# A change to a kernel

A Trainium2 kernel in raw Bass. Each change is traced through the code before it is run; then its result is given, and at the end why.

## The inputs

From the reference program:

~~~python
kernel_name = 'mk_conv_preact_d2_conv_nchw256_r2_5adcac'
_drawn_inputs = setup_inputs
def setup_inputs(seed: int=0):
    np.random.seed(seed)
    _w = jnp.asarray
    def _rec_inputs():
        import jax
        import jax.numpy as jnp
        _gk = jax.random.key(seed)
        x = -0.0003929 + 0.9999 * jax.random.normal(jax.random.fold_in(_gk, 1), (16, 128, 32, 32), jnp.float32)
        return x
    x = _rec_inputs()
    def _L0_conv_setup():
        import jax, jax.numpy as jnp
        import numpy as np
        from jax import lax
        BN_EPS = 1e-05
        key = jax.random.key(seed)
        ks = jax.random.split(key, 4)
        B, C1, H, W = (16, 128, 32, 32)
        E, C2, K = (4, 128, 3)
        x = jax.random.normal(ks[0], (B, C1, H, W), dtype=jnp.float32)
        w_route = jax.random.normal(ks[1], (E, C1), dtype=jnp.float32) * 0.02
        b_route = jnp.zeros((E,), dtype=jnp.float32)
        w_experts = jax.random.normal(ks[2], (E, C2, C1, K, K), dtype=jnp.float32) * 0.02
        bn_gamma = jnp.ones((C2,), dtype=jnp.float32)
        bn_beta = jnp.zeros((C2,), dtype=jnp.float32)
        bn_mean = jnp.zeros((C2,), dtype=jnp.float32)
        bn_var = jnp.ones((C2,), dtype=jnp.float32)
        return {'x': x, 'w_route': w_route, 'b_route': b_route, 'w_experts': w_experts, 'bn_gamma': bn_gamma, 'bn_beta': bn_beta, 'bn_mean': bn_mean, 'bn_var': bn_var}
    _L0_conv_all = _L0_conv_setup()
    _L0_conv_in = {k: v for k, v in _L0_conv_all.items() if k in ('w_route', 'b_route', 'w_experts', 'bn_gamma', 'bn_beta', 'bn_mean', 'bn_var')}
    del _L0_conv_all
    def _L1_conv_setup():
        import jax, jax.numpy as jnp
        import numpy as np
        key = jax.random.key(seed)
        kx, kw = jax.random.split(key)
        x = jax.random.normal(kx, (32, 128, 56, 56), dtype=jnp.float32)
        W = jax.random.normal(kw, (128, 128, 3, 3), dtype=jnp.float32)
        return {'x': x, 'W': W}
    _L1_conv_all = _L1_conv_setup()
    _L1_conv_in = {k: v for k, v in _L1_conv_all.items() if k in ('W',)}
    del _L1_conv_all
    return {'x': x, 'L0_conv_w_route': _L0_conv_in['w_route'], 'L0_conv_b_route': _L0_conv_in['b_route'], 'L0_conv_w_experts': _L0_conv_in['w_experts'], 'L0_conv_bn_gamma': _L0_conv_in['bn_gamma'], 'L0_conv_bn_beta': _L0_conv_in['bn_beta'], 'L0_conv_bn_mean': _L0_conv_in['bn_mean'], 'L0_conv_bn_var': _L0_conv_in['bn_var'], 'L1_conv_W': _L1_conv_in['W']}
def setup_inputs(seed=0):
    import zlib
    import numpy as np
    out = dict(_drawn_inputs(seed))
    spreads = {'L0_conv_b_route': (0.0, 0.381),
     'L0_conv_bn_gamma': (1.0, 0.2),
     'L0_conv_bn_beta': (0.0, 0.1),
     'L0_conv_bn_mean': (0.0, 0.1),
     'L0_conv_bn_var': (1.0, 0.2)}
    factors = {'L0_conv_w_route': 52.774}
    for name, (base, spread) in spreads.items():
        noise = np.random.default_rng([zlib.crc32(name.encode()), seed]).standard_normal(out[name].shape)
        drawn = base * np.exp(spread * noise) if base else spread * noise
        out[name] = jnp.asarray(drawn.astype(out[name].dtype))
    for name, factor in factors.items():
        out[name] = (out[name] * factor).astype(out[name].dtype)
    return out
~~~

## The kernel

This version passes the check below. Parts that the changes do not touch are left out, as marked.

~~~python
from contextlib import ExitStack
import numpy as np
import concourse.bass as bass
from concourse import mybir
F32 = mybir.dt.float32
F16 = mybir.dt.float16
I32 = mybir.dt.int32
ALU = mybir.AluOpType
ACT = mybir.ActivationFunctionType
B, C, H, W = 16, 128, 32, 32
E, K = 4, 3
HW = H * W
GSIZE = 4
PH = H + 2
KCO = K * C
BANK = 512
GN_EPS = 1e-5
BN_EPS = 1e-5
ACT_SCALE = 256.0
ROOT_HW = 32.0
TILES, TROWS = H // 4, 4
POINTS = 6
M1, M2, P1, P2, P0, PINF = range(POINTS)
INVERSE_SCALE = -1.0 / 6.0
# ... lines 25 to 42 stand in the diff
            return ctx.enter_context(nc.sbuf_tensor(name, shape, dt))
        def psum(name, shape):
            return ctx.enter_context(nc.psum_tensor(name, shape, F32))
        def sem(name):
# ... lines 47 to 56 stand in the diff
        minus = sb("minus", [C, BANK])
        sums = sb("sums", [C, TILES, 2, W])
        diffs = sb("diffs", [C, TILES, 2, W])
# ... lines 60 to 65 left out
        ws_raw = sb("ws_raw", [C, K * KCO])
        ws = sb("ws", [C, K * KCO], F16)
        prm = sb("prm", [C, P_COLS])
# ... lines 69 to 77 stand in the diff
        bn_mscale = sb("bn_mscale", [C, 1])
        bn_shift = sb("bn_shift", [C, 1])
        bn_direct = sb("bn_direct", [C, 1])
# ... lines 81 to 93 stand in the diff
        ysum = sb("ysum", [C, B])
        zr = sb("zr", [C, B])
        pooled = sb("pooled", [C, B, E])
        th = sb("th", [C, B, E])
        route = sb("route", [C, B, E])
        pb = psum("pb", [C, TILES, 2, W])
        pa = psum("pa", [C, TILES, 2, W])
        pe_ = psum("pe_", [C, TILES, 2, W])
# ... lines 102 to 109 stand in the diff
        zeroed = sem("zeroed")
        gdist_ready = sem("gdist_ready")
        gge_ready = sem("gge_ready")
        gmat_ready = sem("gmat_ready")
        bn_ve_ready = sem("bn_ve_ready")
        bn_rs_ready = sem("bn_rs_ready")
# ... lines 116 to 133 stand in the diff
        th_ready = sem("th_ready")
        route_ready = sem("route_ready")
        xn_ready = sem("xn_ready")
        mix_first = sem("mix_first")
        mixed = sem("mixed")
# ... lines 139 to 142 left out
        v_ready = sem("v_ready")
        direct_ready = sem("direct_ready")
        m_ready = sem("m_ready")
# ... lines 146 to 161 left out
        ND = 1
# ... lines 163 to 168 stand in the diff
            return ap.rearrange("p t k w -> p (t k w)")
        def wait(eng, s, n):
            if n > 0:
                eng.wait_ge(s, n)
# ... lines 173 to 181 stand in the diff
            return (IN if c < LAG else MID), (2 if c < B else 1)
        def small_bank(c):
            return pc[:, c - 1, :] if c in (1, 2) else ps[:]
        def gnm(c, a, b):
            return small_bank(c)[:, 2 * c + a:2 * c + b]
        def gvar(c, a, b):
            return small_bank(c)[:, 64 + 2 * c + a:64 + 2 * c + b]
# ... lines 189 to 194 left out
        def wait_h(eng, i):
            if i == B - 1:
                eng.wait_ge(h_ready, h_before(i) + 2)
            elif i in DVE_RESIDUAL:
                eng.wait_ge(h_ready, h_before(i) + 1)
            else:
# ... lines 201 to 207 stand in the diff
                return ((BANK, BANK + BANK // 2), (0, BANK), (BANK + BANK // 2, HW))
            return ((0, BANK), (BANK, HW))
        def conv_psum(first, last):
# ... lines 211 to 218 left out
        def _(sp):
            def load(i):
# ... lines 221 to 228 stand in the diff
            load_row(G0, 0)
            load_row(G2, 2)
            load(2)
            load(3)
            sp.dma_start(ws_raw[:], ws_v).then_inc(ws_loaded, 16)
            for i in range(4, B):
                sp.wait_ge(x_loaded[i - 3], 16)
# ... lines 236 to 249 left out
        def _(pool):
            g = nc.gpsimd
            def power(c):
                a, b = cols(c)
                pool.wait_ge(ve_ready, c + 1)
                g.tensor_tensor(rstd[:, c, a:b], ve[:, c, a:b], nhalf[:, a:b], ALU.pow).then_inc(rstd_ready, 1)
            def residual(i):
                pool.wait_ge(silu_ready, silus(i))
                g.dma_start(img(i), flat3(y[i % 2][:]), accum_op=ALU.add).then_inc(added[i % 2], 16)
            def add_output(i):
                pool.wait_ge(h_stored[i], 16)
                pool.wait_ge(evacuated, i + 1)
# ... lines 262 to 270 stand in the diff
            g.tensor_tensor(bn_rs[:], bn_ve[:], nhalf[:, 0:1], ALU.pow).then_inc(bn_rs_ready, 1)
            for c in range(LAG):
# ... lines 273 to 283 left out
        def _(pe):
# ... lines 285 to 288 left out
            def group_means(c):
                a, b = cols(c)
                if b > IN:
                    pe.wait_ge(nm_in_ready, c + 1)
# ... lines 293 to 328 stand in the diff
                    c0, c1 = reach(kx, 0, W, W)
                    mm = mm_(bank[:, :, j, c0:c1], weights[:, kx * C:(kx + 1) * C],
                             V[t % 2][:, :, k, c0 + kx - 1:c1 + kx - 1], start=(n == 0), stop=(n == K - 1))
                return mm
# ... lines 333 to 340 left out
            def plus_points(t):
# ... lines 342 to 344 left out
                for j, k in enumerate((P1, P2)):
                    pe.wait_ge(kernel_ready, 4 * r + k + 1)
                    mm = point(t, pa, j, k, UM[t % 2][:, k, :])
                mm.then_inc(m_ready, 1)
            def end_points(t):
                r = rank(t)
# ... lines 351 to 357 stand in the diff
                r0, r1 = reach(ky, first // W, last // W, H)
                c0, c1 = reach(kx, 0, W, W)
                rows = conv_psum(first, last).rearrange("p (h w) -> p h w", w=W)
                mm = mm_(rows[:, r0 - first // W:r1 - first // W, c0:c1], ws[:, tap * C:(tap + 1) * C],
# ... lines 362 to 372 left out
            def sign_conv_last():
                i = B - 1
                one, two, three = out_parts(i)
                for part, (first, last) in ((0, two), (0, one), (1, one), (1, two), (0, three), (1, three)):
# ... lines 377 to 384 left out
                    if part == 0 and (first, last) == three:
                        pe.wait_ge(sums_ready, 2 * (B - ND))
                    for tap in TAP_ORDER:
                        product(i, part, tap, first, last)
            pe.wait_ge(zeroed, 2)
            warm(WARM[0])
# ... lines 391 to 423 stand in the diff
                    sign_conv_last()
# ... lines 425 to 437 stand in the diff
            activation = nc.scalar.activation
            def mean_in(i):
                act.wait_ge(x_loaded[i], 16)
                wait(act, nm_in_ready, i)
                activation(junk["mean"][:], img(i), ACT.Identity, scale=-1.0 / (HW * ROOT_HW),
                           accum_out=nm[:, i, IN:IN + 1]).then_inc(nm_in_ready, 1)
            def var_in(i):
                act.wait_ge(nm_in_ready, i + 1)
                wait(act, var_in_ready, i)
                activation(junk["var"][:], img(i), ACT.Square, bias=nm[:, i, IN:IN + 1], scale=1.0 / ROOT_HW,
                           accum_out=var[:, i, IN:IN + 1]).then_inc(var_in_ready, 1)
# ... lines 449 to 453 left out
            def var_mid(i):
                c = i + LAG
                wait_h(act, i)
                act.wait_ge(nm_mid_ready, i + 1)
                wait(act, var_mid_ready, i)
                activation(junk["mid"][:], img(i), ACT.Square, bias=nm[:, c, MID:MID + 1], scale=1.0 / ROOT_HW,
                           accum_out=var[:, c, MID:MID + 1]).then_inc(var_mid_ready, 1)
# ... lines 461 to 478 stand in the diff
                act.wait_ge(logits_ready, i + 1)
                activation(th[:, i, :], logits(i), ACT.Tanh, scale=0.5).then_inc(th_ready, 1)
                act.wait_ge(th_ready, i + 1)
# ... lines 482 to 499 stand in the diff
            def copy_minus(t):
                r = rank(t)
                act.wait_ge(m_ready, 3 * r + 1)
                wait(act, sums_ready, 2 * r)
                activation(minus[:], flat3(pb[:]), ACT.Copy).then_inc(minus_ready, 1)
            def silu(i):
# ... lines 506 to 511 left out
                elif i < B - 1:
                    act.wait_ge(y_ready, 4 * (rank(i) + 1))
                    activation(flat3(y[i % 2][:]), flat3(y[i % 2][:]), ACT.Silu, bias=bn_shift[:, 0:1],
                               scale=bn_tiles[:, 0:1], accum_out=ysum[:, i:i + 1]).then_inc(silu_ready, 1)
                else:
                    for half in range(2):
                        act.wait_ge(y_ready, 4 * rank(i) + 4 + 2 * half)
                        part = flat3(y[i % 2][:, half * (TILES // 2):(half + 1) * (TILES // 2), :, :])
                        activation(part, part, ACT.Silu, bias=bn_shift[:, 0:1], scale=bn_tiles[:, 0:1]) \
# ... lines 521 to 527 stand in the diff
                    activation(hi[i % 2][:, first:last, :], img(i).rearrange("p (h w) -> p h w", h=H)[:, first:last, :],
                               ACT.Identity, bias=nbias[:, c, MID:MID + 1], scale=rstd[:, c, MID:MID + 1]) \
                        .then_inc(hi_ready, 1)
            def split_hn(i):
                c = i + LAG
                wait(act, lo_ready, i)
                activation(hn[:], img(i), ACT.Identity, bias=nbias[:, c, MID:MID + 1],
                           scale=rstd[:, c, MID:MID + 1]).then_inc(hn_ready, 1)
            def evacuate(i):
                act.wait_ge(conv_ready, 2 * (i + 1))
# ... lines 538 to 596 stand in the diff
        def _(dve):
# ... lines 598 to 616 stand in the diff
                v.tensor_tensor(bn_full[:], bn_rs[:], prm[:, P_GAMMA:P_GAMMA + 1], ALU.mult).then_inc(bn_ready, 1)
                dve.wait_ge(bn_ready, 1)
                v.tensor_tensor(bn_mscale[:], bn_full[:], prm[:, P_MEAN:P_MEAN + 1], ALU.mult).then_inc(bn_ready, 1)
                v.tensor_scalar(bn_direct[:], bn_full[:], 1.0 / ACT_SCALE, None, ALU.mult).then_inc(bn_ready, 1)
                v.tensor_scalar(bn_tiles[:], bn_full[:], INVERSE_SCALE / ACT_SCALE, None, ALU.mult) \
                 .then_inc(bn_ready, 1)
# ... lines 623 to 665 stand in the diff
                if e == 1:
# ... lines 667 to 678 stand in the diff
                                       op0=ALU.mult, op1=ALU.add).then_inc(even_ready, 1)
# ... lines 680 to 686 stand in the diff
                 .then_inc(kernel_ready, 1)
                dve.wait_ge(even_ready, 2 * r + 2)
                v.scalar_tensor_tensor(out=um[:, first + 1, :], in0=u[:, G1, :], scalar=2.0 * sign,
                                       in1=even[:, 1, :], op0=ALU.mult, op1=ALU.add).then_inc(kernel_ready, 1)
# ... lines 691 to 700 stand in the diff
            def transform(i):
                if i < ND or i >= B:
# ... lines 703 to 717 left out
            def inverse_sums(t):
                r = rank(t)
                dve.wait_ge(minus_ready, r + 1)
                dve.wait_ge(m_ready, 3 * r + 2)
                v.tensor_tensor(flat3(sums[:]), flat3(pa[:]), minus[:], ALU.add).then_inc(sums_ready, 1)
                v.tensor_tensor(flat3(diffs[:]), flat3(pa[:]), minus[:], ALU.subtract).then_inc(sums_ready, 1)
# ... lines 724 to 739 left out
            def inverse_outer(t):
                r, yt = rank(t), y[t % 2]
                dve.wait_ge(outer_ready, 2 * r + 2)
                dve.wait_ge(m_ready, 3 * r + 3)
                for a, b in ((0, TILES // 2), (TILES // 2, TILES)) if t == B - 1 else ((0, TILES),):
                    for k, row, scale in ((0, 0, K_ZERO), (1, 3, K_INF)):
                        v.scalar_tensor_tensor(out=yt[:, a:b, row, :], in0=pe_[:, a:b, k, :], scalar=scale,
                                               in1=outer[:, a:b, k, :], op0=ALU.mult, op1=ALU.add) \
                         .then_inc(y_ready, 1)
            def residual(i):
                dve.wait_ge(silu_ready, silus(i))
                v.tensor_tensor(img(i), flat3(y[i % 2][:]), img(i), ALU.add).then_inc(h_ready, 1)
            def residual_last():
                i = B - 1
                for half in range(2):
                    dve.wait_ge(silu_ready, i + 1 + half)
                    part = img(i)[:, half * BANK:(half + 1) * BANK]
                    rows = flat3(y[i % 2][:, half * (TILES // 2):(half + 1) * (TILES // 2), :, :])
# ... lines 758 to 764 stand in the diff
                dve.wait_ge(hi_ready, i + 1 + (i == B - 1))
                if i >= 2:
                    dve.wait_ge(conv_ready, 2 * (i - 1))
                v.tensor_tensor(flat(lo[i % 2][:]), hn[:], flat(hi[i % 2][:]), ALU.subtract).then_inc(lo_ready, 1)
            def output_part(i, n):
                first, last = out_parts(i)[n]
                dve.wait_ge(conv_ready, 2 * i + 1 + n)
                part = img(i)[:, first:last]
# ... lines 773 to 856 stand in the diff
    from concourse.bass_utils import run_bass_kernel_spmd
# ... lines 858 to 872 left out
~~~

## The check

Each version is built for the chip and then run in the instruction-level simulator with its race detector on. The run must end, and the outputs must be finite and agree with the reference within bounds. A version can fail by a data race, a semaphore race, a deadlock, NaN or inf, wrong values, a read of memory that it has not written, or a refusal by the build. The simulator fills memory that was never written with NaN and refuses most reads of bytes that still belong to an earlier tile.

## Change 1, to the kernel above

~~~diff
--- before.py
+++ after.py
@@ -25,18 +25,21 @@
 K_ZERO, K_INF = -1.5, -6.0
 G0, G2, G1 = 0, 1, 2
 KX_ORDER = (1, 0, 2)
+DIRECT_PARTS = ((G1, (1,)), (G1, (0, 2)), (G0, (0, 1, 2)), (G2, (0, 1, 2)))
 TAP_ORDER = (4, 3, 5, 1, 0, 2, 7, 6, 8)
 MID, IN = 0, 1
 LAG = 3
 CHAINS = B + LAG
 LATE = 2
-WARM = (9, 4)
+RING = 3
+QUARTERS = 4
+WARM = (7, 3)
 P_GAMMA, P_BETA, P_MEAN, P_VAR, P_WROUTE, P_BROUTE, P_COLS = 0, 1, 2, 3, 4, 8, 12
 def build(nc, x, w_experts, w_sign, params, out):
     x_v = x.rearrange("b c h w -> b c (h w)")
     out_v = out.rearrange("b c h w -> b c (h w)")
     we_v = w_experts.rearrange("p k e x o -> p k e (x o)")
-    x_halves = x.rearrange("b c (s h) w -> b s c (h w)", s=2)
+    x_quarters = x.rearrange("b c (s h) w -> b s c (h w)", s=QUARTERS)
     ws_v = w_sign.rearrange("p y x o -> p (y x o)")
     with ExitStack() as ctx:
         def sb(name, shape, dt=F32):
@@ -47,10 +50,10 @@
             return ctx.enter_context(nc.semaphore(name))
         X = sb("X", [C, B * HW])
         we = sb("we", [C, E, K, KCO])
-        U = [sb(f"U{p}", [C, K, KCO]) for p in range(2)]
+        U = [sb(f"U{p}", [C, K, KCO]) for p in range(RING)]
         UM = [sb(f"UM{p}", [C, 4, KCO]) for p in range(2)]
         even = sb("even", [C, 2, KCO])
-        xn = [sb(f"xn{p}", [C, PH, W]) for p in range(2)]
+        xn = [sb(f"xn{p}", [C, PH, W]) for p in range(RING)]
         e_rows = sb("e_rows", [C, TILES, TROWS, W])
         f_rows = sb("f_rows", [C, TILES, 2, W])
         V = [sb(f"V{p}", [C, TILES, POINTS, W]) for p in range(2)]
@@ -69,9 +72,10 @@
         ones = sb("ones", [C, C])
         gdist = sb("gdist", [C, C], I32)
         gge = sb("gge", [C, C])
+        gsum = sb("gsum", [C, C])
         gmat = sb("gmat", [C, C])
-        gmat_hw = sb("gmat_hw", [C, C])
         nhalf = sb("nhalf", [C, 2])
+        epsilon = sb("epsilon", [C, 1])
         bn_ve = sb("bn_ve", [C, 1])
         bn_rs = sb("bn_rs", [C, 1])
         bn_full = sb("bn_full", [C, 1])
@@ -81,13 +85,15 @@
         bn_tiles = sb("bn_tiles", [C, 1])
         bshare = sb("bshare", [C, E])
         wroute = sb("wroute", [C, E])
-        halves = {i: sb(f"halves{i}", [C, 2, 6]) for i in (0, 1, B - 1)}
+        parts = {i: sb(f"parts{i}", [C, n, 6]) for i, n in ((0, QUARTERS), (1, 2), (B - 1, 2))}
         agg = {i: sb(f"agg{i}", [C, 2]) for i in (0, 1, B - 1)}
         junk = {n: sb(f"junk_{n}", [C, HW]) for n in ("mean", "var", "mid")}
         warm_out = sb("warm_out", [C, 1])
         nm = sb("nm", [C, CHAINS, 2])
         var = sb("var", [C, CHAINS, 2])
+        dev = sb("dev", [C, B])
         dev2 = sb("dev2", [C, CHAINS, 2])
+        spread = sb("spread", [C, CHAINS, 2])
         ve = sb("ve", [C, CHAINS, 2])
         rstd = sb("rstd", [C, CHAINS, 2])
         nbias = sb("nbias", [C, CHAINS, 2])
@@ -102,8 +108,8 @@
         pc = psum("pc", [C, 2, BANK])
         pd = psum("pd", [C, 2, BANK])
         ps = psum("ps", [C, BANK])
-        x_half_loaded = sem("x_half_loaded")
-        x_loaded = [sem(f"x_loaded{i}") for i in range(B)]
+        x_quarter_loaded = [sem(f"x_quarter_loaded{q}") for q in range(QUARTERS)]
+        x_loaded = {i: sem(f"x_loaded{i}") for i in range(1, B)}
         we_loaded = [sem(f"we_loaded{g}") for g in range(K)]
         ws_loaded = sem("ws_loaded")
         prm_loaded = sem("prm_loaded")
@@ -116,18 +122,21 @@
         bn_ready = sem("bn_ready")
         route_prm_ready = sem("route_prm_ready")
         ws_ready = sem("ws_ready")
-        halves_ready = sem("halves_ready")
+        parts_ready = sem("parts_ready")
         agg_ready = sem("agg_ready")
         nm_in_ready = sem("nm_in_ready")
         nm_mid_ready = sem("nm_mid_ready")
         var_in_ready = sem("var_in_ready")
         var_mid_ready = sem("var_mid_ready")
         gnm_ready = sem("gnm_ready")
+        dev_ready = sem("dev_ready")
         dev2_ready = sem("dev2_ready")
+        spread_ready = sem("spread_ready")
         gvar_ready = sem("gvar_ready")
         ve_ready = sem("ve_ready")
         rstd_ready = sem("rstd_ready")
-        nbias_ready = sem("nbias_ready")
+        nbias_mid_ready = sem("nbias_mid_ready")
+        nbias_in_ready = sem("nbias_in_ready")
         zr_ready = sem("zr_ready")
         pooled_ready = sem("pooled_ready")
         logits_ready = sem("logits_ready")
@@ -163,6 +172,9 @@
         DVE_RESIDUAL = (0, B - 2, B - 1)
         def img(i):
             return X[:, i * HW:(i + 1) * HW]
+        def quarter(q):
+            n = HW // QUARTERS
+            return img(0)[:, q * n:(q + 1) * n]
         def flat(ap):
             return ap.rearrange("p a b -> p (a b)")
         def flat3(ap):
@@ -173,9 +185,13 @@
         def rank(t):
             return max(t - ND, 0)
         def mixes_before(t):
-            return K * (E - 1) * min(t, ND) + (E - 1) * rank(t)
+            return len(DIRECT_PARTS) * (E - 1) * min(t, ND) + (E - 1) * rank(t)
         def firsts_before(t):
-            return K * min(t, ND) + rank(t)
+            return len(DIRECT_PARTS) * min(t, ND) + rank(t)
+        def kernel_part(u, part):
+            g, taps = DIRECT_PARTS[part]
+            row = u[:, g, :].rearrange("p (k n) -> p k n", k=K)
+            return row[:, taps[0]:taps[-1] + 1:max(taps[-1] - taps[0], 2) if len(taps) == 2 else 1, :]
         def direct_bank(i):
             return (pc, pd)[i + 2 - ND]
         def cols(c):
@@ -201,7 +217,7 @@
                 eng.wait_ge(added[i % 2], 16 * (dma_added_before(i) + 1))
         def silus(i):
             return i + 1 + (i == B - 1)
-        def dev2s(c):
+        def columns_to(c):
             return sum(cols(k)[1] - cols(k)[0] for k in range(c + 1))
         def out_parts(i):
             if i == B - 1:
@@ -221,8 +237,8 @@
                 sp.dma_start(img(i), x_v[i, :, :]).then_inc(x_loaded[i], 16)
             def load_row(slot, row):
                 sp.dma_start(we[:, :, slot, :], we_v[:, row, :, :]).then_inc(we_loaded[slot], 16)
-            sp.dma_start(img(0)[:, 0:BANK], x_halves[0, 0, :, :]).then_inc(x_half_loaded, 16)
-            sp.dma_start(img(0)[:, BANK:HW], x_halves[0, 1, :, :]).then_inc(x_loaded[0], 16)
+            for q in (0, 2):
+                sp.dma_start(quarter(q), x_quarters[0, q, :, :]).then_inc(x_quarter_loaded[q], 16)
             sp.dma_start(prm[:], params).then_inc(prm_loaded, 16)
             load(1)
             load_row(G1, 1)
@@ -262,9 +278,10 @@
                 g.dma_start(out_v[i, :, :], ev[i % 2][:], accum_op=ALU.add).then_inc(out_added[i % 2], 16)
             g.memset(nhalf[:], -0.5).then_inc(zeroed, 1)
             g.memset(ones[:], 1.0).then_inc(zeroed, 1)
+            g.memset(epsilon[:], GN_EPS / ACT_SCALE ** 2).then_inc(zeroed, 1)
             g.iota(gdist[:], [[GSIZE, C // GSIZE], [0, GSIZE]], base=0, channel_multiplier=-1) \
              .then_inc(gdist_ready, 1)
-            for p in range(2):
+            for p in range(RING):
                 g.memset(xn[p][:, 0:PH:PH - 1, :], 0.0).then_inc(zeroed, 1)
             pool.wait_ge(zeroed, 1)
             pool.wait_ge(bn_ve_ready, 1)
@@ -293,36 +310,33 @@
                 if a == MID:
                     pe.wait_ge(nm_mid_ready, c - LAG + 1)
                 if c > 2:
-                    last = 1 if c == 3 else c
-                    pe.wait_ge(nbias_ready, last)
-                    pe.wait_ge(zr_ready, min(last, B))
-                    pe.wait_ge(th_ready, min(last, B))
-                mm_(gnm(c, a, b), gmat[:], nm[:, c, a:b], start=True, stop=True).then_inc(gnm_ready, 1)
+                    wait(pe, nbias_mid_ready, c - LAG)
+                    pe.wait_ge(nbias_in_ready, min(c, B))
+                    pe.wait_ge(dev_ready, min(c, B))
+                    pe.wait_ge(th_ready, min(c, B))
+                mm_(gnm(c, a, b), gsum[:], nm[:, c, a:b], start=True, stop=True).then_inc(gnm_ready, 1)
             def group_vars(c):
                 a, b = cols(c)
-                if b > IN:
-                    pe.wait_ge(var_in_ready, c + 1)
-                if a == MID:
-                    pe.wait_ge(var_mid_ready, c - LAG + 1)
-                pe.wait_ge(dev2_ready, dev2s(c))
-                mm_(gvar(c, a, b), gmat[:], var[:, c, a:b], start=True, stop=False)
-                mm_(gvar(c, a, b), gmat_hw[:], dev2[:, c, a:b], start=False, stop=True).then_inc(gvar_ready, 1)
+                pe.wait_ge(spread_ready, columns_to(c))
+                mm_(gvar(c, a, b), gmat[:], spread[:, c, a:b], start=True, stop=True).then_inc(gvar_ready, 1)
             def route_logits(i):
                 pe.wait_ge(pooled_ready, i + 1)
                 mm_(logits(i), ones[:], pooled[:, i, :], start=True, stop=True).then_inc(logits_ready, 1)
-            def direct_part(i, n, half):
-                slot, ky = ((G1, 1), (G0, 0), (G2, 2))[n]
-                pe.wait_ge(xn_ready, 1 if i == n == half == 0 else i + 2)
-                pe.wait_ge(mixed, mixes_before(i) + (E - 1) * (n + 1))
+            def direct_part(i, part, half):
+                slot, taps = DIRECT_PARTS[part]
+                ky = {G0: 0, G1: 1, G2: 2}[slot]
+                last = part == len(DIRECT_PARTS) - 1
+                pe.wait_ge(xn_ready, 1 if i == part == half == 0 else i + 2)
+                pe.wait_ge(mixed, mixes_before(i) + (E - 1) * (part + 1))
                 r0, r1 = reach(ky, half * (H // 2), (half + 1) * (H // 2), H)
                 rows = direct_bank(i)[:, half, :].rearrange("p (h w) -> p h w", w=W)
-                for kx in KX_ORDER:
+                for kx in taps:
                     c0, c1 = reach(kx, 0, W, W)
                     mm = mm_(rows[:, r0 - half * (H // 2):r1 - half * (H // 2), c0:c1],
-                             U[i % 2][:, slot, kx * C:(kx + 1) * C],
-                             xn[i % 2][:, r0 + ky:r1 + ky, c0 + kx - 1:c1 + kx - 1],
-                             start=(n == 0 and kx == KX_ORDER[0]), stop=(n == K - 1 and kx == KX_ORDER[-1]))
-                if n == K - 1:
+                             U[i % RING][:, slot, kx * C:(kx + 1) * C],
+                             xn[i % RING][:, r0 + ky:r1 + ky, c0 + kx - 1:c1 + kx - 1],
+                             start=(part == 0), stop=(last and kx == taps[-1]))
+                if last:
                     mm.then_inc(direct_ready, 1)
             def point(t, bank, j, k, weights):
                 for n, kx in enumerate(KX_ORDER):
@@ -351,7 +365,7 @@
                 pe.wait_ge(v_ready, 5 * r + 5)
                 wait(pe, y_ready, 4 * r)
                 for j, (k, slot) in enumerate(((P0, G0), (PINF, G2))):
-                    mm = point(t, pe_, j, k, U[t % 2][:, slot, :])
+                    mm = point(t, pe_, j, k, U[t % RING][:, slot, :])
                 mm.then_inc(m_ready, 1)
             def product(i, part, tap, first, last):
                 ky, kx = tap // K, tap % K
@@ -391,33 +405,34 @@
             pe.wait_ge(gmat_ready, 2)
             group_means(0)
             group_vars(0)
+            route_logits(0)
             group_means(1)
             group_vars(1)
-            route_logits(0)
-            route_logits(1)
             warm(WARM[1])
             direct_part(0, 0, 0)
             direct_part(0, 0, 1)
             direct_part(0, 1, 0)
+            route_logits(1)
+            direct_part(0, 1, 1)
+            direct_part(0, 2, 0)
             group_means(2)
-            direct_part(0, 1, 1)
+            direct_part(0, 2, 1)
             group_vars(2)
-            direct_part(0, 2, 0)
+            direct_part(0, 3, 0)
             route_logits(2)
-            direct_part(0, 2, 1)
+            direct_part(0, 3, 1)
             for t in range(1, B + 1):
+                c = t + LAG - 1
                 if t < B:
                     minus_points(t)
                     if t == 1:
-                        group_means(t + LAG - 1)
+                        group_means(c)
                     else:
-                        group_vars(t + LAG - 1)
+                        group_vars(c)
                     plus_points(t)
                     if t == 1:
-                        group_vars(t + LAG - 1)
+                        group_vars(c)
                     end_points(t)
-                    if t + LAG - 1 < B:
-                        route_logits(t + LAG - 1)
                 if t == 1:
                     pe.wait_ge(ws_ready, 1)
                 if t == B:
@@ -425,13 +440,15 @@
                 else:
                     sign_half(t - 1, 0, 0)
                     sign_half(t - 1, 0, 1)
+                    if c < B:
+                        route_logits(c)
                     if t == B - 1:
-                        group_means(t + LAG)
+                        group_means(c + 1)
                     sign_half(t - 1, 1, 0)
                     if t < B - 1:
-                        group_means(t + LAG)
+                        group_means(c + 1)
                     else:
-                        group_vars(t + LAG)
+                        group_vars(c + 1)
                     sign_half(t - 1, 1, 1)
         @block.scalar
         def _(act):
@@ -461,18 +478,44 @@
             def deviations(c):
                 a, b = cols(c)
                 act.wait_ge(gnm_ready, c + 1)
+                if b > IN:
+                    act.wait_ge(nm_in_ready, c + 1)
+                    act.wait_ge(var_in_ready, c + 1)
+                if a == MID:
+                    act.wait_ge(nm_mid_ready, c - LAG + 1)
+                    act.wait_ge(var_mid_ready, c - LAG + 1)
                 for k in range(a, b):
                     activation(dev2[:, c, k:k + 1], gnm(c, k, k + 1), ACT.Square, bias=nm[:, c, k:k + 1],
-                               scale=-1.0).then_inc(dev2_ready, 1)
+                               scale=-1.0 / ROOT_HW).then_inc(dev2_ready, 1)
+                if b > IN:
+                    activation(dev[:, c:c + 1], gnm(c, IN, IN + 1), ACT.Identity, bias=nm[:, c, IN:IN + 1],
+                               scale=-1.0 / ROOT_HW).then_inc(dev_ready, 1)
+                for k in range(a, b):
+                    act.wait_ge(dev2_ready, columns_to(c) - (b - 1 - k))
+                    activation(spread[:, c, k:k + 1], dev2[:, c, k:k + 1], ACT.Identity, bias=var[:, c, k:k + 1],
+                               scale=float(HW)).then_inc(spread_ready, 1)
+            def variance(c):
+                a, b = cols(c)
+                act.wait_ge(gvar_ready, c + 1)
+                activation(ve[:, c, a:b], gvar(c, a, b), ACT.Identity, bias=epsilon[:, 0:1],
+                           scale=1.0 / ACT_SCALE ** 2).then_inc(ve_ready, 1)
+            def bias(c, k):
+                act.wait_ge(rstd_ready, c + 1)
+                activation(nbias[:, c, k:k + 1], gnm(c, k, k + 1), ACT.Copy,
+                           scale=rstd[:, c, k:k + 1]).then_inc((nbias_mid_ready, nbias_in_ready)[k], 1)
+            def pooled_plane(i):
+                act.wait_ge(dev_ready, i + 1)
+                activation(zr[:, i:i + 1], dev[:, i:i + 1], ACT.Copy, scale=rstd[:, i, IN:IN + 1]) \
+                    .then_inc(zr_ready, 1)
             def normalise(i):
-                act.wait_ge(nbias_ready, i + 1)
-                if i - 2 >= ND:
-                    act.wait_ge(v_ready, 5 * (rank(i - 2) + 1))
-                elif i - 2 >= 0:
-                    act.wait_ge(direct_ready, 2 * (i - 1))
+                act.wait_ge(nbias_in_ready, i + 1)
+                if i - RING >= ND:
+                    act.wait_ge(v_ready, 5 * (rank(i - RING) + 1))
+                elif i - RING >= 0:
+                    act.wait_ge(direct_ready, 2 * (i - RING + 1))
                 normalise_rows(i, 0, H)
             def normalise_rows(i, first, last):
-                activation(xn[i % 2][:, 1 + first:1 + last, :],
+                activation(xn[i % RING][:, 1 + first:1 + last, :],
                            img(i).rearrange("p (h w) -> p h w", h=H)[:, first:last, :], ACT.Identity,
                            bias=nbias[:, i, IN:IN + 1], scale=rstd[:, i, IN:IN + 1]).then_inc(xn_ready, 1)
             def routing(i):
@@ -482,18 +525,19 @@
                 activation(route[:, i, :], th[:, i, :], ACT.Copy, bias=0.5, scale=0.5).then_inc(route_ready, 1)
             def mix(i):
                 act.wait_ge(route_ready, i + 1)
-                if i - 2 >= ND:
-                    act.wait_ge(m_ready, 3 * (rank(i - 2) + 1))
-                elif i - 2 >= 0:
-                    act.wait_ge(direct_ready, 2 * (i - 1))
+                if i - RING >= ND:
+                    act.wait_ge(m_ready, 3 * (rank(i - RING) + 1))
+                elif i - RING >= 0:
+                    act.wait_ge(direct_ready, 2 * (i - RING + 1))
                 for g in range(K):
                     act.wait_ge(we_loaded[g], 16)
-                activation(flat(U[i % 2][:]), flat(we[:, 0, :, :]), ACT.Copy,
+                activation(flat(U[i % RING][:]), flat(we[:, 0, :, :]), ACT.Copy,
                            scale=route[:, i, 0:1]).then_inc(mix_first, 1)
-            def mix_first_row(i, g):
+            def mix_first_part(i, part):
                 act.wait_ge(route_ready, i + 1)
-                act.wait_ge(we_loaded[g], 16)
-                activation(U[i % 2][:, g, :], we[:, 0, g, :], ACT.Copy, scale=route[:, i, 0:1]).then_inc(mix_first, 1)
+                act.wait_ge(we_loaded[DIRECT_PARTS[part][0]], 16)
+                activation(kernel_part(U[i % RING], part), kernel_part(we[:, 0, :, :], part), ACT.Copy,
+                           scale=route[:, i, 0:1]).then_inc(mix_first, 1)
             def sign_weights():
                 act.wait_ge(ws_loaded, 16)
                 activation(ws[:], ws_raw[:], ACT.Sign).then_inc(ws_ready, 1)
@@ -521,7 +565,7 @@
                             .then_inc(silu_ready, 1)
             def split_hi(i):
                 c = i + LAG
-                act.wait_ge(nbias_ready, c + 1)
+                act.wait_ge(nbias_mid_ready, i + 1)
                 if i >= 2:
                     act.wait_ge(conv_ready, 2 * (i - 1))
                 for first, last in ((0, H // 2 + 1), (H // 2 + 1, H)) if i == B - 1 else ((0, H),):
@@ -538,59 +582,76 @@
                 if i >= 2:
                     act.wait_ge(out_added[i % 2], 16 * (i // 2))
                 activation(ev[i % 2][:], flat(pc[:]), ACT.Copy, scale=1.0 / ACT_SCALE).then_inc(evacuated, 1)
+            for q in (1, 3):
+                act.dma_start(quarter(q), x_quarters[0, q, :, :]).then_inc(x_quarter_loaded[q], 16)
             act.wait_ge(zeroed, 1)
             activation(warm_out[:], nhalf[:, 0:1], ACT.Silu)
-            act.wait_ge(zeroed, 4)
-            act.wait_ge(nm_in_ready, 1)
+            act.wait_ge(zeroed, 3 + RING)
             deviations(0)
-            act.wait_ge(nm_in_ready, 2)
-            deviations(1)
-            act.wait_ge(nbias_ready, 1)
+            variance(0)
+            bias(0, IN)
+            pooled_plane(0)
             normalise_rows(0, 0, H // 2 + 1)
             routing(0)
-            mix_first_row(0, G1)
+            mix_first_part(0, 0)
+            deviations(1)
+            mix_first_part(0, 1)
             normalise_rows(0, H // 2 + 1, H)
-            mix_first_row(0, G0)
-            mix_first_row(0, G2)
+            variance(1)
+            mix_first_part(0, 2)
+            bias(1, IN)
+            pooled_plane(1)
+            normalise(1)
+            mix_first_part(0, 3)
             routing(1)
-            normalise(1)
             mix(1)
             mean_in(2)
             var_in(2)
             deviations(2)
             mean_in(3)
-            sign_weights()
+            variance(2)
+            bias(2, IN)
+            pooled_plane(2)
             normalise(2)
             routing(2)
-            var_in(3)
+            mix(2)
             silu(0)
             mean_mid(0)
-            mix(2)
+            var_in(3)
             for t in range(1, B):
+                c = t + LAG - 1
                 if t == 1:
                     copy_minus(t)
-                    var_mid(t - 1)
-                    deviations(t + LAG - 1)
+                var_mid(t - 1)
+                deviations(c)
+                if t == 1:
+                    sign_weights()
                 else:
-                    var_mid(t - 1)
-                    deviations(t + LAG - 1)
                     copy_minus(t)
+                variance(c)
                 if t >= 2:
                     evacuate(t - 2)
+                bias(c, MID)
                 split_hi(t - 1)
+                if c < B:
+                    bias(c, IN)
+                    pooled_plane(c)
                 split_hn(t - 1)
-                if t + 2 < B:
-                    normalise(t + 2)
-                    routing(t + 2)
+                if c < B:
+                    normalise(c)
                 silu(t)
                 if t < B - 1:
                     mean_mid(t)
-                if t + 2 < B:
-                    mix(t + 2)
-                if t + LAG < B:
-                    mean_in(t + LAG)
-                    var_in(t + LAG)
+                if c + 1 < B:
+                    mean_in(c + 1)
+                if c < B:
+                    routing(c)
+                    mix(c)
+                if c + 1 < B:
+                    var_in(c + 1)
             deviations(CHAINS - 1)
+            variance(CHAINS - 1)
+            bias(CHAINS - 1, MID)
             split_hi(B - 1)
             split_hn(B - 1)
         @block.vector
@@ -598,19 +659,19 @@
             v = nc.vector
             def group_matrix():
                 dve.wait_ge(gdist_ready, 1)
-                v.tensor_scalar(gge[:], gdist[:], -float(GSIZE - 1), 1.0 / GSIZE, ALU.is_ge, ALU.mult) \
+                v.tensor_scalar(gge[:], gdist[:], -float(GSIZE - 1), ROOT_HW / GSIZE, ALU.is_ge, ALU.mult) \
                  .then_inc(gge_ready, 1)
                 dve.wait_ge(gge_ready, 1)
-                v.scalar_tensor_tensor(out=gmat[:], in0=gdist[:], scalar=0.0, in1=gge[:], op0=ALU.is_le,
+                v.scalar_tensor_tensor(out=gsum[:], in0=gdist[:], scalar=0.0, in1=gge[:], op0=ALU.is_le,
                                        op1=ALU.mult).then_inc(gmat_ready, 1)
                 dve.wait_ge(gmat_ready, 1)
-                v.tensor_scalar(gmat_hw[:], gmat[:], float(HW), None, ALU.mult).then_inc(gmat_ready, 1)
+                v.tensor_scalar(gmat[:], gsum[:], 1.0 / ROOT_HW, None, ALU.mult).then_inc(gmat_ready, 1)
             def parameters():
                 dve.wait_ge(prm_loaded, 16)
                 v.tensor_scalar(bn_ve[:], prm[:, P_VAR:P_VAR + 1], BN_EPS, None, ALU.add).then_inc(bn_ve_ready, 1)
                 v.tensor_scalar(bshare[:], prm[:, P_BROUTE:P_BROUTE + E], 1.0 / C, None, ALU.mult) \
                  .then_inc(route_prm_ready, 1)
-                v.tensor_scalar(wroute[:], prm[:, P_WROUTE:P_WROUTE + E], ROOT_HW / ACT_SCALE, None, ALU.mult) \
+                v.tensor_scalar(wroute[:], prm[:, P_WROUTE:P_WROUTE + E], -ROOT_HW / ACT_SCALE, None, ALU.mult) \
                  .then_inc(route_prm_ready, 1)
             def batch_norm():
                 dve.wait_ge(bn_rs_ready, 1)
@@ -623,43 +684,30 @@
                 dve.wait_ge(bn_ready, 2)
                 v.tensor_tensor(bn_shift[:], prm[:, P_BETA:P_BETA + 1], bn_mscale[:], ALU.subtract) \
                  .then_inc(bn_ready, 1)
-            def half_stats(i, half):
-                v.bn_stats(halves[i][:, half, :], img(i)[:, half * BANK:(half + 1) * BANK]).then_inc(halves_ready, 1)
+            def part_stats(i, n):
+                size = HW // parts[i].shape[1]
+                v.bn_stats(parts[i][:, n, :], img(i)[:, n * size:(n + 1) * size]).then_inc(parts_ready, 1)
             def aggregate(i, c, k, nm_ready, var_ready):
-                n = 1 + (0, 1, B - 1).index(i)
-                dve.wait_ge(halves_ready, 2 * n)
-                v.bn_aggr(agg[i][:], halves[i][:]).then_inc(agg_ready, 1)
-                dve.wait_ge(agg_ready, n)
+                dve.wait_ge(parts_ready, {0: QUARTERS, 1: QUARTERS + 2, B - 1: QUARTERS + 4}[i])
+                v.bn_aggr(agg[i][:], parts[i][:]).then_inc(agg_ready, 1)
+                dve.wait_ge(agg_ready, 1 + (0, 1, B - 1).index(i))
                 v.tensor_scalar(nm[:, c, k:k + 1], agg[i][:, 0:1], -1.0 / ROOT_HW, None, ALU.mult) \
                  .then_inc(nm_ready, 1)
                 v.tensor_scalar(var[:, c, k:k + 1], agg[i][:, 1:2], 1.0, None, ALU.mult).then_inc(var_ready, 1)
-            def variance(c):
-                a, b = cols(c)
-                dve.wait_ge(gvar_ready, c + 1)
-                v.tensor_scalar(ve[:, c, a:b], gvar(c, a, b), 1.0 / ACT_SCALE ** 2, GN_EPS / ACT_SCALE ** 2,
-                                ALU.mult, ALU.add).then_inc(ve_ready, 1)
-            def biases(c):
-                a, b = cols(c)
-                dve.wait_ge(rstd_ready, c + 1)
-                v.scalar_tensor_tensor(out=nbias[:, c, a:b], in0=gnm(c, a, b), scalar=ROOT_HW,
-                                       in1=rstd[:, c, a:b], op0=ALU.mult, op1=ALU.mult).then_inc(nbias_ready, 1)
-                if c < B:
-                    v.scalar_tensor_tensor(out=zr[:, c:c + 1], in0=gnm(c, IN, IN + 1), scalar=nm[:, c, IN:IN + 1],
-                                           in1=rstd[:, c, IN:IN + 1], op0=ALU.subtract, op1=ALU.mult) \
-                     .then_inc(zr_ready, 1)
             def pool_routes(c):
                 if c < B:
                     dve.wait_ge(zr_ready, c + 1)
                     v.scalar_tensor_tensor(out=pooled[:, c, :], in0=wroute[:], scalar=zr[:, c:c + 1], in1=bshare[:],
                                            op0=ALU.mult, op1=ALU.add).then_inc(pooled_ready, 1)
-            def mix_row(i, n):
-                g = (G1, G0, G2)[n]
-                dve.wait_ge(mix_first, K * i + n + 1)
+            def mix_part(i, part):
+                n = len(DIRECT_PARTS) * i + part
+                dve.wait_ge(mix_first, n + 1)
                 for e in range(1, E):
                     if e > 1:
-                        dve.wait_ge(mixed, mixes_before(i) + (E - 1) * n + e - 1)
-                    v.scalar_tensor_tensor(out=U[i % 2][:, g, :], in0=we[:, e, g, :], scalar=route[:, i, e:e + 1],
-                                           in1=U[i % 2][:, g, :], op0=ALU.mult, op1=ALU.add).then_inc(mixed, 1)
+                        dve.wait_ge(mixed, (E - 1) * n + e - 1)
+                    u = kernel_part(U[i % RING], part)
+                    v.scalar_tensor_tensor(out=u, in0=kernel_part(we[:, e, :, :], part), scalar=route[:, i, e:e + 1],
+                                           in1=u, op0=ALU.mult, op1=ALU.add).then_inc(mixed, 1)
             def mix(i, e):
                 if i < ND or i >= B:
                     return
@@ -667,12 +715,12 @@
                     dve.wait_ge(mix_first, firsts_before(i) + 1)
                 else:
                     dve.wait_ge(mixed, mixes_before(i) + e - 1)
-                v.scalar_tensor_tensor(out=flat(U[i % 2][:]), in0=flat(we[:, e, :, :]), scalar=route[:, i, e:e + 1],
-                                       in1=flat(U[i % 2][:]), op0=ALU.mult, op1=ALU.add).then_inc(mixed, 1)
+                v.scalar_tensor_tensor(out=flat(U[i % RING][:]), in0=flat(we[:, e, :, :]), scalar=route[:, i, e:e + 1],
+                                       in1=flat(U[i % RING][:]), op0=ALU.mult, op1=ALU.add).then_inc(mixed, 1)
             def even_rows(i):
                 if i < ND or i >= B:
                     return
-                u = U[i % 2]
+                u = U[i % RING]
                 dve.wait_ge(mixed, mixes_before(i + 1))
                 v.tensor_tensor(even[:, 0, :], u[:, G0, :], u[:, G2, :], ALU.add).then_inc(even_ready, 1)
                 v.scalar_tensor_tensor(out=even[:, 1, :], in0=u[:, G2, :], scalar=4.0, in1=u[:, G0, :],
@@ -680,7 +728,7 @@
             def kernel_rows(i, sign):
                 if i < ND or i >= B:
                     return
-                u, um, r = U[i % 2], UM[i % 2], rank(i)
+                u, um, r = U[i % RING], UM[i % 2], rank(i)
                 first = M1 if sign < 0 else P1
                 dve.wait_ge(even_ready, 2 * r + 1)
                 v.tensor_tensor(um[:, first, :], even[:, 0, :], u[:, G1, :], ALU.subtract if sign < 0 else ALU.add) \
@@ -691,10 +739,10 @@
             def transform_sums(i):
                 if i < ND or i >= B:
                     return
-                rows = lambda first: xn[i % 2][:, first:first + H, :].rearrange("p (t k) w -> p t (k w)", k=TROWS)
+                rows = lambda first: xn[i % RING][:, first:first + H, :].rearrange("p (t k) w -> p t (k w)", k=TROWS)
                 dve.wait_ge(xn_ready, i + 2)
-                v.scalar_tensor_tensor(out=flat3(e_rows[:]), in0=flat(xn[i % 2][:, 0:H, :]), scalar=-4.0,
-                                       in1=flat(xn[i % 2][:, 2:2 + H, :]), op0=ALU.mult, op1=ALU.add) \
+                v.scalar_tensor_tensor(out=flat3(e_rows[:]), in0=flat(xn[i % RING][:, 0:H, :]), scalar=-4.0,
+                                       in1=flat(xn[i % RING][:, 2:2 + H, :]), op0=ALU.mult, op1=ALU.add) \
                  .then_inc(e_ready, 1)
                 v.tensor_tensor(f_rows[:].rearrange("p t k w -> p t (k w)"), rows(2)[:, :, W:3 * W],
                                 rows(0)[:, :, W:3 * W], ALU.subtract).then_inc(f_ready, 1)
@@ -758,7 +806,7 @@
                     v.tensor_tensor(part, rows, part, ALU.add).then_inc(h_ready, 1)
                 for half in range(2):
                     dve.wait_ge(h_ready, h_before(i) + half + 1)
-                    half_stats(i, half)
+                    part_stats(i, half)
                 aggregate(i, CHAINS - 1, MID, nm_mid_ready, var_mid_ready)
             def low_part(i):
                 dve.wait_ge(hn_ready, i + 1)
@@ -773,84 +821,59 @@
                 v.scalar_tensor_tensor(out=part, in0=conv_psum(first, last), scalar=1.0 / ACT_SCALE, in1=part,
                                        op0=ALU.mult, op1=ALU.add).then_inc(out_ready, 1)
             group_matrix()
-            dve.wait_ge(x_half_loaded, 16)
-            half_stats(0, 0)
-            dve.wait_ge(x_loaded[0], 16)
-            half_stats(0, 1)
+            for q in range(QUARTERS):
+                dve.wait_ge(x_quarter_loaded[q], 16)
+                part_stats(0, q)
             aggregate(0, 0, IN, nm_in_ready, var_in_ready)
             parameters()
+            dve.wait_ge(route_prm_ready, 2)
             dve.wait_ge(x_loaded[1], 16)
-            half_stats(1, 0)
-            half_stats(1, 1)
+            part_stats(1, 0)
+            pool_routes(0)
+            part_stats(1, 1)
             aggregate(1, 1, IN, nm_in_ready, var_in_ready)
-            variance(0)
-            dve.wait_ge(route_prm_ready, 2)
-            biases(0)
-            pool_routes(0)
-            variance(1)
-            biases(1)
+            mix_part(0, 0)
+            mix_part(0, 1)
+            batch_norm()
+            mix_part(0, 2)
             pool_routes(1)
-            batch_norm()
-            mix_row(0, 0)
-            mix_row(0, 1)
-            mix_row(0, 2)
+            mix_part(0, 3)
             transform_sums(1)
             transform(1)
             mix(1, 1)
-            variance(2)
             mix(1, 2)
-            biases(2)
+            mix(1, 3)
             pool_routes(2)
-            mix(1, 3)
             even_rows(1)
             kernel_rows(1, -1)
             kernel_rows(1, 1)
-            transform_sums(2)
-            transform(2)
-            residual(0)
-            mix(2, 1)
             for t in range(1, B):
-                c = t + LAG - 1
+                transform_sums(t + 1)
                 if t == 1:
-                    variance(c)
-                    inverse_sums(t)
-                    biases(c)
-                    pool_routes(c)
-                    inverse_inner(t)
-                    inverse_outer(t)
-                    mix(t + 1, 2)
-                    low_part(t - 1)
-                    mix(t + 1, 3)
-                    even_rows(t + 1)
-                    kernel_rows(t + 1, -1)
-                    kernel_rows(t + 1, 1)
-                else:
+                    residual(0)
+                transform(t + 1)
+                if t > 1:
                     mix(t + 1, 1)
-                    mix(t + 1, 2)
-                    mix(t + 1, 3)
-                    even_rows(t + 1)
-                    variance(c)
-                    kernel_rows(t + 1, -1)
-                    biases(c)
-                    pool_routes(c)
-                    kernel_rows(t + 1, 1)
-                    inverse_sums(t)
-                    inverse_inner(t)
-                    inverse_outer(t)
-                    low_part(t - 1)
-                transform_sums(t + 2)
-                if t in DVE_RESIDUAL and ND <= t < B - 1:
-                    residual(t)
-                transform(t + 2)
-                if t == B - 1:
-                    residual_last()
-                    variance(CHAINS - 1)
-                    biases(CHAINS - 1)
-                    output_part(B - 2, 0)
-                    output_part(B - 2, 1)
-                    low_part(B - 1)
-                    for n in range(len(out_parts(B - 1))):
-                        output_part(B - 1, n)
+                if t - 1 in DVE_RESIDUAL and t - 1 >= ND:
+                    residual(t - 1)
+                inverse_sums(t)
+                inverse_inner(t)
+                inverse_outer(t)
+                if t == 1:
+                    mix(t + 1, 1)
+                low_part(t - 1)
+                mix(t + 1, 2)
+                pool_routes(t + LAG - 1)
+                mix(t + 1, 3)
+                even_rows(t + 1)
+                kernel_rows(t + 1, -1)
+                kernel_rows(t + 1, 1)
+            residual_last()
+            output_part(B - 2, 0)
+            output_part(B - 2, 1)
+            low_part(B - 1)
+            for n in range(len(out_parts(B - 1))):
+                output_part(B - 1, n)
 def kernel(x, L0_conv_w_route, L0_conv_b_route, L0_conv_w_experts, L0_conv_bn_gamma, L0_conv_bn_beta,
            L0_conv_bn_mean, L0_conv_bn_var, L1_conv_W):
     import concourse.bacc as bacc
~~~

### Trace

1. Hunks in order.
 - Constants: DIRECT_PARTS, RING=3, QUARTERS=4, WARM shortened.
 - Buffers: U and xn become rings of 3. gsum, epsilon, parts, dev and spread arrive. gmat_hw and halves go.
 - Semaphores: x_quarter_loaded[4], parts_ready, dev_ready, spread_ready, and nbias_ready split in two. x_loaded becomes a dict from 1.
 - Helpers: quarter, kernel_part, new mix counts.
 - SP and ACT issue the quarter loads. Pool adds one memset and a third xn border.
 - PE: group_means uses gsum, group_vars is one matmul, direct_part has four parts, route_logits moves.
 - ACT takes variance, bias and pooled_plane. DVE loses them and its loop is reordered.

2. Space. U adds 3*384*4 = 4608 B and xn adds 34*32*4 = 4352 B. The printed large tensors: X 65536, we 18432, U 13824, UM 12288, even 3072, xn 13056, e_rows 4096, f_rows 2048, V 12288, minus/sums/diffs 6144, ws_raw 4608, ws 2304, junk 12288, five matrices 2560, giving 172544 B. Lines 60 to 65 are left out. If they hold outer, y, hi, lo, hn and ev at the sizes their uses imply, they add about 30720 B. That makes about 203264 B plus under 3 KB of small tiles, against about 208 KiB. It fits, though the sum rests partly on inferred sizes.

3. Algebra. gge is now ROOT_HW/GSIZE, so gsum is 8 inside a group and gmat = gsum/32 = 0.25. nm is -mean/32, so gnm = -group mean.
 - dev2 = Square(-gnm/32 + nm), the same deviation as before.
 - bias = gnm*rstd, equal to the old 32*gnm*rstd.
 - spread = 1024*dev2 + var, averaged by gmat, equals the old two-matmul sum.
 - ve adds epsilon = GN_EPS/256², as before.
 - dev = nm - old gnm has the opposite sign to the old zr, and wroute is negated. Values agree.

4. Does epsilon exist before ACT reads it? zeroed counts nhalf, ones, epsilon and three xn borders, which is 6. ACT waits `zeroed, 3 + RING` = 6. PE needs 2, nhalf and ones, which are still the first two.

5. Loads. x_quarters slices 8 rows, 256 elements, matching quarter(q). Each quarter has its own semaphore and DVE waits 16 on each. SP's loop waits x_loaded[i-3] from i=4, so key 0 is not used there. mean_in starts at 2. ACT reads img(0) only after nbias, which follows DVE's statistics and therefore all four waits.

6. kernel_part: taps (1,) gives 1:2:1; (0,2) gives 0:3:2; three taps give 0:3:1. Part 0 is the centre tap of G1, which covers the whole half bank, so `start=(part == 0)` writes every element before the smaller taps add. stop falls only on the last tap of part 3, where direct_ready is incremented; two halves give 2.

7. Mix counts. mix_part(0, n) raises mixed to 3(n+1); direct_part waits 3*(part+1). After four parts mixed = 12 = mixes_before(1) and mix_first = 4 = firsts_before(1). DVE mix(1,1) waits mix_first 5, given by ACT mix(1). even_rows(1) waits 15. These agree. parts_ready gives 4, 6, 8, as aggregate asks.

8. Same-engine reads after writes on ACT. spread waits dev2_ready at columns_to(c)-(b-1-k): for c=3, k=0 waits total-1 and k=1 the total. var and nm are waited for at the top of deviations. pooled_plane waits dev_ready i+1, and rstd was waited for in bias(c, IN). split_hi waits nbias_mid i+1, and bias(c, MID) makes it c-LAG+1 = t. normalise waits nbias_in i+1. All are closed.

9. Ring reuse. ACT mix(3) overwrites U[0] and waits direct_ready 2. mix(4) overwrites U[1] and waits m_ready 3, the end of end_points(1). PE's earlier points waited for kernel_ready 1 to 4 of that image, so DVE's reads of U are behind it too. normalise(3) waits direct_ready 2; normalise(4) waits v_ready 5. UM[(t+1)%2] is written after inverse(t), which waits m_ready of image t, later than PE's reads at t-1.

10. Bank ps, shared by PE writes and ACT reads. Is dev's read of gnm ordered before group_vars writes gvar in the same bank? group_vars waits only spread_ready. spread is behind dev on ACT, whose queue is strict FIFO by the Trainium skill's PSUM page, and its increment fires on its completion. So dev is past. route_logits(c) waits pooled, from zr, which is behind both bias reads and variance on ACT. group_means(c+1) waits th c+1, nbias_mid c-2, nbias_in and dev, so the logits read is also past. For c=17, group_means(18) waits nbias_mid 15, which bias(17, MID) gives. Chains 1 and 2 sit in pc; their last ACT reads precede split_hi(0), before sign_half(0) would need its hi data. The product waits are left out.

11. Deadlock, prologue. PE blocks at route_logits(0) until zr(0): deviations(0), variance(0), Pool power(0), bias, pooled_plane and DVE pool_routes(0) need nothing later from PE. DVE waits x_loaded[1] first, a free load. PE then group_means(1), from aggregate(1), which DVE issues before mix_part(0,0). ACT routing(0) and deviations(1) follow.
 PE's route_logits(1) stands after direct_part(0,1,0), needing mixed 6; DVE pool_routes(1) stands after mix_part(0,2), whose first term ACT issues after variance(1), whose gvar is already on PE. group_means(2) needs mixed 9 and mean_in(2), after ACT mix(1), which needs logits(1). No cycle appears.

12. Trip t=1. var_mid(0) needs residual(0); DVE reaches it after transform_sums(2), which needs normalise(2), earlier on ACT.

13. Trip t=7, c=9. ACT routing(9) waits logits(9), which PE issues after sign_half(6,0,1). pooled(9) comes from DVE after low_part(6) and mix(8,2); hn(6) and mix_first(8) are both earlier on ACT. silu(7) needs inverse(7), which precedes these. group_means(10) needs mean_mid(7) and mean_in(10), both before mix(9). It closes.

14. Last trips. At ACT t=15, var_mid(14) needs residual(14), which DVE issues at t=15 ahead of inverse(15). DVE finishes t=14 on low_part(13) and mix(15), both already served by ACT. At t=15 ACT reaches deviations(18), which waits for PE group_means(18), fed by residual_last after silu(15). group_vars(18) follows spread. Both close.

15. Operand forms: Copy with a [P,1] scale from SBUF and a PSUM input, and Identity with a pointer bias, are forms ACTIVATE takes. Pool touches no PSUM.

16. Weighing. Nothing traced leads to a failure. The riskiest new access is dev's PSUM read beside the gvar write, closed by `pe.wait_ge(spread_ready, columns_to(c))` behind it in ACT's queue. Remaining doubt lies in left-out lines, Pool's loop and the space total. The forecast is a pass.

Verdict before the run: it passes the check (chance of passing: 82 in 100).

### Result

The version failed with a data race.

~~~text
RaceCondition: Single-core race (core 0)
READ(nbias) without proper synchronization with prior op WRITE(nbias) which is Activation instruction #8, but this READ is only synchronized with Activation instructions through #7.
Prior Instruction I-1556 : ACT Activation wait:S[rstd_ready]>=1 out=[dt.float32@nbias_set+1:[[38, 128], [1, 1]]] in=[dt.float32@ps_set+1:[[512, 128], [1, 1]], 0, dt.float32@rstd_set+1:[[38, 128], [1, 1]], 0] func=ActivationFunctionType.Copy  update:S[nbias_in_ready]++1
Current Instruction I-1559 : ACT Activation out=[dt.float32@xn0_set+32:[[1088, 128], [1, 544]]] in=[dt.float32@X_set:[[16384, 128], [1, 544]], dt.float32@nbias_set+1:[[38, 128], [1, 1]], dt.float32@rstd_set+1:[[38, 128], [1, 1]], 0] func=ActivationFunctionType.Identity  update:S[xn_ready]++1
~~~

## Trying a fix

The message names `bias(0, IN)`, Activation instruction #8, as the writer of `nbias`: it waits `rstd_ready` 1 and raises `nbias_in_ready`. The reader, I-1559, is `normalise_rows(0, 0, H // 2 + 1)`: it takes 17 rows, 544 elements, of image 0 into `xn0_set`, with no wait, while ACT has synchronised only through #7. Before the change ACT stood on `act.wait_ge(nbias_ready, 1)` here, because DVE wrote the bias. The change moved the write onto ACT and dropped that wait. `pooled_plane(0)` between them waits `dev_ready` 1, whose write precedes the bias write. Queue order does not make a same-engine read after a write safe, so the repair can supply a wait on `nbias_in_ready` 1 before the first half. Inside `normalise_rows` it would repeat the wait of `normalise`. The second half of image 0 is covered by the same wait; `normalise` and `split_hi` already wait for their own bias.

~~~diff
--- before.py
+++ after.py
@@ -592,4 +592,5 @@
             bias(0, IN)
             pooled_plane(0)
+            act.wait_ge(nbias_in_ready, 1)
             normalise_rows(0, 0, H // 2 + 1)
             routing(0)
~~~

`bias(0, IN)` is the only first producer of `nbias_in_ready`, and it stands ahead of the new wait on ACT, so count 1 is reached without anything later and no deadlock is added. Both halves of image 0 then read a finished bias. No space or count changes. The run stopped early in the prologue, so a later fault in the reordered loops, in Pool's left-out order or in the values could have been hidden. The printed waits trace clean, so a pass is more likely than not. Chance of passing: 83 in 100.

The patched version passed the check.

The run confirms that a wait on `nbias_in_ready` 1 ahead of the first `normalise_rows` call clears the race, and that no later fault showed in this check; the patched version was not run on a chip. The patch cures the fault. It gives up nothing of the change: the reader needed that bias anyway. The wait could also stand in `normalise_rows`, in place of the one in `normalise`.

## Why change 1 failed

The rule that decides the case is in the message: queue position on ACT does not synchronize a read with an earlier ACT write; a wait or an explicit drain must. While DVE wrote `nbias`, the cross-engine wait in the prologue supplied it. The increment fires on completion of the write, so a wait on it is enough.

On a chip, the Trainium skill's Vector engine page measures an ACT accumulator output read stale as the next op's scale. Here `pooled_plane(0)` stands between, and that page's intervening op that removes the staleness is a DVE op. Harm is unclear and not run.

The trace in hindsight. Step 8 set out to check same-engine reads after writes on ACT and ended "All are closed". For nbias it looked at `split_hi` and `normalise`: "normalise waits nbias_in i+1". The direct calls `normalise_rows(0, 0, H // 2 + 1)` and `normalise_rows(0, H // 2 + 1, H)` were not visited; the wait sits in `normalise`, not in the helper that they call. The removed line `act.wait_ge(nbias_ready, 1)`, printed just above the old call, had no `nbias_in_ready` successor.

Step 5's "only after nbias" is about ACT's read of img(0) behind the quarter loads, and that order holds: `deviations(0)` waits `nm_in_ready`, which DVE raises after all four quarter waits. It does not order the read of nbias itself.

Step 10 is a different case: there PE does wait on a semaphore, `spread_ready`, raised by an ACT instruction behind dev. The patched version keeps those lines and passed the check, which settles nothing about the chip.

To carry over. When a producer moves onto its consumer's own engine, list every call site of the consuming helper, direct calls included, and before each find a wait or an explicit drain that puts the read after the completion of that write, directly or through another engine; program order on ACT does not count.
